# A change to a kernel

A Trainium2 kernel in Tile. Each change is traced through the code before it is run; then its result is given, and at the end why.

## The inputs

From the reference program:

~~~python
kernel_name = 'mk_flamingo_gated_d1_seqx_r4_439fe1'
~~~

The reference program's inputs, by name, type and shape:

~~~text
x: float32 [8, 256, 512]
ctx_2048: float32 [8, 256, 512]
g_xattn: float32 [1]
g_ffn: float32 [1]
L0_xattn_Wq: float32 [1024, 512]
L0_xattn_Wk: float32 [512, 128]
L0_xattn_Wv: float32 [512, 128]
L0_xattn_Wsk: float32 [512, 128]
L0_xattn_Wsv: float32 [512, 128]
L0_xattn_Wo: float32 [512, 512]
L0_ffn_w_router: float32 [512, 128]
L0_ffn_w_gate: float32 [512, 2048]
L0_ffn_w_up: float32 [512, 2048]
L0_ffn_w_down: float32 [256, 512]
L0_ffn_amplitudes: float32 [128, 8, 2]
L0_ffn_expert_scale: float32 [128]
L0_ffn_shared_w_gate: float32 [512, 512]
L0_ffn_shared_w_up: float32 [512, 512]
L0_ffn_shared_w_down: float32 [512, 512]
~~~

## The kernel

This version passes the check below. Lines that stand in the diff are not repeated here, as marked.

~~~python
from contextlib import ExitStack
from itertools import chain
import concourse.bass as bass
import concourse.tile as tile
from concourse import mybir
from concourse._compat import with_exitstack
from concourse.masks import make_identity
F32 = mybir.dt.float32
I32 = mybir.dt.int32
AF = mybir.ActivationFunctionType
ALU = mybir.AluOpType
AX = mybir.AxisListType
P = 128
B, T, HID = 8, 256, 512
NT = T // P
NC = HID // P
H, HK, D = 32, 8, 16
G = H // HK
NPAIR = HK // 2
Q = 32
NB = T // Q
NW = 3
# ... lines 23 to 29 stand in the diff
LN_EPS, EPS = 1e-5, 1e-8
MASKED = 1e32
@with_exitstack
def gated_block(
    ctx: ExitStack,
    tc: tile.TileContext,
    x: bass.AP,
    context_t: bass.AP,
    g_xattn: bass.AP,
    g_ffn: bass.AP,
    wq: bass.AP,
    wk: bass.AP,
    wv: bass.AP,
    wsk: bass.AP,
    wsv: bass.AP,
    wo: bass.AP,
    w_router: bass.AP,
    w_gate: bass.AP,
    w_up: bass.AP,
    w_down: bass.AP,
    amplitudes: bass.AP,
    expert_scale: bass.AP,
    sw_gate: bass.AP,
    sw_up: bass.AP,
    sw_down: bass.AP,
    out: bass.AP,
):
    nc = tc.nc
    const = ctx.enter_context(tc.tile_pool(name="const", bufs=1))
# ... lines 59 to 82 stand in the diff
    for half, eng in enumerate((nc.scalar, nc.sync)):
        eng.dma_start(
            wq_sb[:, half * NC : (half + 1) * NC, :],
            wq[half * HID : (half + 1) * HID].rearrange("(c p) n -> p c n", p=P),
# ... lines 87 to 93 stand in the diff
    nc.gpsimd.memset(neghalf, -0.5)
    def norm(xt, tiles, name):
        n = len(tiles)
        stats = small.tile([P, NT, 6], F32, tag="stats", name=f"st_{name}")
        mv = small.tile([P, NT, 2], F32, tag="mv", name=f"mv_{name}")
        for j, t in enumerate(tiles):
            nc.vector.bn_stats(stats[:, j, :], xt[:, t, :])
            nc.vector.bn_aggr(mv[:, j, :], stats[:, j, :])
        veps = small.tile([P, NT], F32, tag="veps", name=f"ve_{name}")
        nc.vector.tensor_scalar(veps[:, :n], mv[:, :n, 1], LN_EPS, None, op0=ALU.add)
        rstd = small.tile([P, NT], F32, tag="rstd", name=f"rs_{name}")
        nc.gpsimd.tensor_tensor(rstd[:, :n], veps[:, :n], neghalf[:, :n], ALU.pow)
        def normed():
            xns = []
            for j, t in enumerate(tiles):
                xn = two.tile([P, HID], F32, tag="xn", name=f"xn_{name}_{t}")
                nc.vector.tensor_scalar(
                    xn, xt[:, t, :], mv[:, j, 0:1], rstd[:, j : j + 1],
                    op0=ALU.subtract, op1=ALU.mult,
                )
                xns.append(xn)
            return xns
        return normed
    def transposed(dst, src, t, name, bank):
        pt = bank([P, NC, P], f"tr_{name}_{t}")
        for c in range(NC):
            nc.tensor.transpose(pt[:, c, :], src[:, c * P : (c + 1) * P], ident)
        return lambda: nc.scalar.copy(dst[:, :, t * P : (t + 1) * P], pt)
    first_normed = norm(loaded[0][0], range(NT), "a0")()
    rows_i = const.tile([P, 1], I32, tag="rows_i", name="rows_i")
    nc.gpsimd.iota(rows_i, pattern=[[0, 1]], base=0, channel_multiplier=1)
    odd_i = const.tile([P, 1], I32, tag="odd_i", name="odd_i")
    nc.vector.tensor_scalar(
        odd_i, rows_i, D, D.bit_length() - 1, op0=ALU.bitwise_and, op1=ALU.logical_shift_right
    )
    kmask = const.tile([P, 2], F32, tag="kmask", name="kmask")
    nc.vector.tensor_copy(kmask[:, 1:2], odd_i)
# ... lines 131 to 137 stand in the diff
        nc.gpsimd.iota(
            d, pattern=[[-1, NW * Q]], base=WIN, channel_multiplier=1,
            allow_small_or_imprecise_dtypes=True,
        )
        nc.gpsimd.affine_select(
            out=d, in_=d, compare_op=ALU.is_ge, fill=MASKED, base=WIN,
            pattern=[[-1, NW * Q]], channel_multiplier=1,
        )
        nc.gpsimd.affine_select(
            out=d, in_=d, compare_op=ALU.is_ge, fill=MASKED, base=-1,
            pattern=[[1, NW * Q]], channel_multiplier=-1,
        )
        nc.gpsimd.memset(slope[g * Q : (g + 1) * Q, :], 2.0 ** (-8.0 * g / H))
    nbias = const.tile([P, HK, NW * Q], F32, tag="nbias", name="nbias")
    for kv in range(HK):
        nc.gpsimd.tensor_scalar(
            nbias[:, kv], dist, slope, 2.0 ** (-8.0 * G * kv / H), op0=ALU.mult, op1=ALU.mult
        )
    vpad = const.tile([P, NT * 2, (2 * HK + 1) * D], F32, tag="vpad", name="vpad")
    nc.gpsimd.memset(vpad.rearrange("p a n -> p (a n)"), 0.0)
    vbd = const.tile([P, P // Q, NT * 2, HK, 2 * D], F32, tag="vbd", name="vbd")
    gates = const.tile([P, 2], F32, tag="gates", name="gates")
    tg = const.tile([P, 2], F32, tag="tg", name="tg")
    wo_sb = const.tile([P, 2, 2, HID], F32, tag="wo", name="wo")
    mix = const.tile([E, NK], F32, tag="mix", name="mix")
    later = {}
    def other_weights():
        nc.sync.dma_start(gates[:, 0:1], g_xattn.partition_broadcast(P))
        nc.sync.dma_start(gates[:, 1:2], g_ffn.partition_broadcast(P))
        wo_v = wo.rearrange("(c kg r) n -> c r kg n", c=4, kg=4)
        for c in range(4):
            nc.sync.dma_start(
                wo_sb[c * 32 : (c + 1) * 32].rearrange("r kh gp n -> r (kh gp) n"), wo_v[c]
            )
        amp = const.tile([E, NK, 2], F32, tag="amp", name="amp")
# ... lines 173 to 181 stand in the diff
    def coefficients(amp, escale):
        nc.scalar.activation(tg, gates, AF.Tanh)
        psq = const.tile([E, NK, 2], F32, tag="psq", name="psq")
        nc.gpsimd.tensor_tensor(psq, amp, amp, ALU.mult)
        nc.gpsimd.tensor_tensor(mix, psq[:, :, 0], psq[:, :, 1], ALU.add)
        msum = const.tile([E, 1], F32, tag="msum", name="msum")
        nc.vector.tensor_reduce(msum, mix, AX.X, ALU.add)
        nc.vector.tensor_scalar(msum, msum, EPS, None, op0=ALU.add)
        mrec = const.tile([E, 1], F32, tag="mrec", name="mrec")
        nc.vector.reciprocal(mrec, msum)
# ... lines 192 to 216 stand in the diff
        else:
            normed = norm(xt, range(NT), f"a{b}")
            yield 3.0
            xns = normed()
# ... lines 221 to 231 stand in the diff
                nc.tensor.matmul(
                    pk[:, s, :], lhsT=w_sb[:, c, :], rhs=src[:, c, :],
                    start=(c == 0), stop=(c == NC - 1),
                )
            yield AFTER
        for par in range(2):
            for s in range(2):
# ... lines 239 to 247 stand in the diff
                    pq, lhsT=wq_sb[:, c, g * P : (g + 1) * P],
                    rhs=(ctT if c < NC else xnT)[:, c % NC, :],
                    start=(c == 0), stop=(c == 2 * NC - 1),
                )
                if c % NC == NC - 1:
                    yield AFTER
# ... lines 254 to 261 stand in the diff
                for c in range(NC):
                    nc.tensor.matmul(
                        pv[:, t, s, :], lhsT=src[:, c, t * P : (t + 1) * P], rhs=w_sb[:, c, :],
                        start=(c == 0), stop=(c == NC - 1),
                    )
            yield AFTER
        nc.scalar.copy(
# ... lines 269 to 274 stand in the diff
        oT = two.tile([P, 2, 2, T], F32, tag="xo", name=f"oT_{b}")
        groups = [
            (par, qb)
            for t in range(NT)
            for par in range(2)
            for qb in range(t * NB // NT, (t + 1) * NB // NT, 2)
        ]
        def seen(row, qb):
            return row.rearrange("p (s k) -> p s k", s=2)[:, :, max(0, NW - 1 - qb) * Q :]
        def score(i):
            par, qb0 = groups[i]
            scs = [
                ps_sc.tile([P, 2 * COLS + P], F32, tag="sc", name=f"sc_{b}_{i}_{p}")
                for p in range(NPAIR)
            ]
            for j in range(2):
                qb = qb0 + j
                first = max(0, qb - NW + 1)
                for p in range(NPAIR):
                    rows = slice(32 * p, 32 * (p + 1))
                    nc.tensor.matmul(
                        seen(scs[p][:, j * COLS : (j + 1) * COLS], qb),
                        lhsT=qT[rows, qb].rearrange("p g q -> p (g q)"),
                        rhs=kT[rows, par, :, first * Q : (qb + 1) * Q],
                        start=True, stop=True,
                    )
            return scs
        def soften(i, j, p, scs, pr, nmax, den):
            par, qb0 = groups[i]
            part = seen(pr[:, p, :], qb0 + j)
            n = part.shape[2]
            bias = nbias[:, 2 * p + par, NW * Q - n :]
            nc.vector.tensor_tensor_reduce(
                out=part, in0=seen(scs[p][:, j * COLS : (j + 1) * COLS], qb0 + j),
                in1=bass.AP(
                    tensor=bias.tensor, offset=bias.offset,
                    ap=[list(bias.ap[0]), [0, 2], [1, n]],
                ),
                scale=1.0, scalar=3.0e38, op0=ALU.add, op1=ALU.min,
                accum_out=nmax[:, p : p + 1],
            )
            nc.scalar.activation(
                part, part, AF.Exp, bias=nmax[:, p : p + 1], scale=-1.0,
                accum_out=den[:, p : p + 1],
            )
        def divide(i, j, pr, den):
            rden = small.tile([P, NPAIR], F32, tag="rden", name=f"rd_{b}_{i}_{j}")
            nc.vector.reciprocal(rden, den)
            for p in range(NPAIR):
                part = seen(pr[:, p, :], groups[i][1] + j)
                nc.gpsimd.tensor_scalar(
                    part, part, rden[:, p : p + 1], 1.0, op0=ALU.mult, op1=ALU.mult
                )
        def turn(u, pr, pt):
            qb = groups[u // 2][1] + u % 2
            lo = max(0, NW - 1 - qb) * Q
            nc.vector.transpose(
                pt[:, u % 4].rearrange("p c (s k) -> p (c s) k", s=2)[:, :, lo:],
                pr.rearrange("p c (s k) -> p (c s) k", s=2)[:, :, lo:],
            )
        def values(m, s, pt, scs):
            par, qb0 = groups[2 * m]
            kbs = range(max(0, qb0 - NW + 1), qb0 + P // Q)
            for kb in kbs:
                lo, hi = max(kb, qb0) - qb0, min(kb + NW - qb0, P // Q)
                for c in range(NPAIR):
                    for gp in range(2):
                        rows = slice(64 * gp, 64 * (gp + 1))
                        col = (s * NW + NW - 1 - qb0 - lo + kb) * Q
                        at = pt[rows, lo, c, col : col + Q]
                        moving = bass.AP(
                            tensor=at.tensor, offset=at.offset,
                            ap=[list(at.ap[0]), [NPAIR * COLS - Q, hi - lo], [1, Q]],
                        )
                        nc.tensor.matmul(
                            scs[gp][
                                32 * c : 32 * (c + 1), 2 * COLS + lo * Q : 2 * COLS + hi * Q
                            ],
                            lhsT=vbd[
                                rows, kb % (P // Q), kb // (P // Q) * 2 + s, 2 * c + par, :
                            ],
                            rhs=moving,
                            start=(kb == kbs[0] and s == 0),
                            stop=(kb == kbs[-1] and s == 1),
                            skip_group_check=True,
                        )
        def take(m, scs):
            par, qb0 = groups[2 * m]
            for gp in range(2):
                nc.scalar.copy(
                    oT[:, gp, par, qb0 * Q : qb0 * Q + P], scs[gp][:, 2 * COLS :]
                )
        n = len(groups)
        prs, dens, pts = {}, {}, {}
        for u in range(2 * n + 4):
            i, j = divmod(u, 2)
            if u == 1:
                for qd in range(P // Q):
                    for g in range(G):
                        at = D * (1 - g % 2)
                        nc.sync.dma_start(
                            vbd[g * Q : (g + 1) * Q, qd].rearrange("p a k r -> p a (k r)"),
                            vpad[qd * Q : (qd + 1) * Q, :, at : at + 2 * HK * D],
                        )
            m = i // 2 - 1 if i >= 3 and i % 2 else None
            if j == 0:
                if i < n:
                    scs = score(i)
                elif m is not None:
                    scs = [
                        ps_sc.tile([P, 2 * COLS + P], F32, tag="sc", name=f"sc_{b}_{i}_{p}")
                        for p in range(2)
                    ]
            if m is not None:
                values(m, j, pts[m], scs)
            if i < n:
                prs[u] = three.tile([P, NPAIR, COLS], F32, tag="pr", name=f"pr_{b}_{u}")
                nmax = small.tile([P, NPAIR], F32, tag="nmax", name=f"nm_{b}_{u}")
                dens[u] = small.tile([P, NPAIR], F32, tag="den", name=f"dn_{b}_{u}")
            yield 1.0
            for step, ps in enumerate(((0,), (1, 2), (3,))):
                for p in ps:
                    if i < n:
                        soften(i, j, p, scs, prs[u], nmax, dens[u])
                if step == 1 and j == 1 and m is not None:
                    take(m, scs)
                    if m == n // 4 - 1:
                        start(tail(b, 0, oT), 0.37, total=37.0)
                if step == 0 and 0 <= u - 1 < 2 * n:
                    divide((u - 1) // 2, (u - 1) % 2, prs[u - 1], dens.pop(u - 1))
                if step == 2 and 0 <= u - 2 < 2 * n:
                    k = (u - 2) // 4
                    if (u - 2) % 4 == 0:
                        pts[k] = two.tile(
                            [P, P // Q, NPAIR, COLS], F32, tag="pt", name=f"pt_{b}_{k}"
                        )
                    turn(u - 2, prs.pop(u - 2), pts[k])
                if u < 2 * n + 2:
                    yield 1.0 if i < n else 0.5
# ... lines 414 to 425 stand in the diff
                po, lhsT=oT[:, ch // 2, ch % 2, t * P : (t + 1) * P],
                rhs=wo_sb[:, ch % 2, ch // 2, :], start=(ch == 0), stop=(ch == 3),
            )
        yield 4.5
        nc.vector.scalar_tensor_tensor(
# ... lines 431 to 436 stand in the diff
        yield 3.0
# ... lines 438 to 447 stand in the diff
                pl, lhsT=hT[:, c, t * P : (t + 1) * P], rhs=later["wr"][:, c, :],
                start=(c == 0), stop=(c == NC - 1),
            )
# ... lines 451 to 460 stand in the diff
        nc.vector.tensor_scalar(prob[:, :E], prob[:, :E], rden, None, op0=ALU.mult)
        top = small.tile([P, 8], F32, tag="top", name=f"top_{n}")
        nc.vector.max(out=top, in_=prob[:, :E])
        tsum = small.tile([P, 1], F32, tag="tsum", name=f"tsum_{n}")
        nc.vector.tensor_reduce(tsum, top[:, :TOPK], AX.X, ALU.add)
        nc.vector.memset(top[:, TOPK:], -1.0)
        rest = one.tile([P, E + 4], F32, tag="rest", name=f"rest_{n}")
        nc.vector.match_replace(out=rest, in_to_replace=top, in_values=prob, imm_value=0.0)
        sel = rest[:, :E]
        nc.vector.tensor_sub(sel, prob[:, :E], sel)
        nc.vector.tensor_scalar(tsum, tsum, EPS, None, op0=ALU.add)
# ... lines 472 to 589 stand in the diff
        active.append([now[0] if at is None else at, gen, length / total])
    def run(until):
        while active:
            item = min(active, key=lambda a: a[0])
            if item[0] >= until:
                return
            now[0] = item[0]
            cost = next(item[1], None)
            if cost is None:
                active.remove(item)
            else:
                item[0] += cost * item[2]
    with tc.manual_schedule():
        chunks = chain(project(0), project(1))
# ... lines 604 to 610 stand in the diff
                next(chunks, None)
            if k == 24:
                coefficients(*coef_in)
            if at % 2 == 0 and active:
                next(active[0][1], None)
# ... lines 616 to 627 stand in the diff
    "L0_xattn_Wq", "L0_xattn_Wk", "L0_xattn_Wv", "L0_xattn_Wsk", "L0_xattn_Wsv", "L0_xattn_Wo",
    "L0_ffn_w_router", "L0_ffn_w_gate", "L0_ffn_w_up", "L0_ffn_w_down",
    "L0_ffn_amplitudes", "L0_ffn_expert_scale",
    "L0_ffn_shared_w_gate", "L0_ffn_shared_w_up", "L0_ffn_shared_w_down",
]
def kernel(**inputs):
    import numpy as np
    import concourse.bacc as bacc
    from concourse.bass_utils import run_bass_kernel_spmd
    nc = bacc.Bacc("TRN2", target_bir_lowering=False, num_devices=1)
    arrays, args = {}, []
    for name in _INS:
        a = np.asarray(inputs[name])
        if name == "L0_xattn_Wq":
            a = a.reshape(-1, HK, G, D).transpose(0, 2, 1, 3).reshape(a.shape)
        if name == "ctx_2048":
            a = a.transpose(0, 2, 1)
        a = np.ascontiguousarray(a)
        arrays[f"in_{name}"] = a
        args.append(
            nc.dram_tensor(f"in_{name}", a.shape, mybir.dt.from_np(a.dtype), kind="ExternalInput").ap()
        )
    args.append(nc.dram_tensor("out_0", (B, T, HID), F32, kind="ExternalOutput").ap())
    with tile.TileContext(nc) as tc:
        gated_block(tc, *args)
    r = run_bass_kernel_spmd(nc, [arrays], core_ids=[0])
    return r.results[0]["out_0"]
~~~

## The check

Each version is built for the chip and then run in the instruction-level simulator with its race detector on. The run must end, and the outputs must be finite and agree with the reference within bounds. A version can fail by a data race, a semaphore race, a deadlock, NaN or inf, wrong values, a read of memory that it has not written, or a refusal by the build. The simulator fills memory that was never written with NaN and refuses most reads of bytes that still belong to an earlier tile. Tile gives a tile its slot at its first write; tiles of one tag take their slots in the order in which the code first writes them, while other ready work may be reordered; a deadlock over slots is found when the kernel is built. The race detector takes semaphore waits and drains, with what follows from them, as order. Queue order serves between TensorE's matmuls and transposes, except in the row-tile case below; on another engine it does not order a compute instruction's write after an earlier compute instruction's read, whatever the distance. It also counts as data races, when nothing orders them, two engines on one PSUM bank and 32-partition quadrant, reads included; two matmuls from different row tiles of one tiling mode into one bank and quadrant; and two Pool instructions in which different Q7 cores both read or both write the same 16 partitions, the cores being counted from each operand's start partition. A wait on an engine's compute instruction covers its earlier compute instructions. Most reads of SBUF or PSUM bytes last written under another tensor's name are refused, padding included.

## Change 1, to the kernel above

~~~diff
--- before.py
+++ after.py
@@ -23,7 +23,6 @@
 WIN = 64
 COLS = 2 * NW * Q
 NK, I = 8, 256
-NK2 = NK // 2
 E, TOPK = 128, 4
 SI = 512
 NSI = SI // P
@@ -59,24 +58,40 @@
     one = ctx.enter_context(tc.tile_pool(name="one", bufs=1))
     two = ctx.enter_context(tc.tile_pool(name="two", bufs=2))
     three = ctx.enter_context(tc.tile_pool(name="three", bufs=3))
+    four = ctx.enter_context(tc.tile_pool(name="four", bufs=4))
     small = ctx.enter_context(tc.tile_pool(name="small", bufs=4))
     PS = bass.MemoryType.PSUM
     ps_sc = ctx.enter_context(tc.tile_pool(name="ps_sc", bufs=4, space=PS))
-    ps_pj = ctx.enter_context(tc.tile_pool(name="ps_pj", bufs=1, space=PS))
-    ps_tl = ctx.enter_context(tc.tile_pool(name="ps_tl", bufs=1, space=PS))
-    ps_gu = ctx.enter_context(tc.tile_pool(name="ps_gu", bufs=2, space=PS))
+    ps_one = ctx.enter_context(tc.tile_pool(name="ps_one", bufs=1, space=PS))
+    ps_gu = ctx.enter_context(tc.tile_pool(name="ps_gu", bufs=1, space=PS))
+    sums = ctx.enter_context(
+        tc.tile_pool(name="sums", bufs=1, space=bass.MemoryType.DRAM)
+    )
+    pair = [ps_gu.tile([P, 2, T], F32, tag=f"pair{j}", name=f"pair{j}") for j in range(2)]
+    seeded = ps_gu.tile([P, 2, T], F32, tag="seeded", name="seeded")
+    turns = [0]
+    def next_pair():
+        turns[0] += 1
+        return pair[turns[0] % 2]
+    held = [False]
+    def hold():
+        while held[0]:
+            yield 0.4
+        held[0] = True
     loaded = {}
     def load(b):
         xt = three.tile([P, NT, HID], F32, tag="x", name=f"x_{b}")
-        ctT = two.tile([P, NC, T], F32, tag="ctT", name=f"ctT_{b}")
         nc.sync.dma_start(xt, x[b].rearrange("(t p) d -> p t d", p=P))
+        return xt
+    def load_context(b):
+        ctT = one.tile([P, NC, T], F32, tag="ctT", name=f"ctT_{b}")
         nc.sync.dma_start(ctT, context_t[b].rearrange("(c p) t -> p c t", p=P))
-        loaded[b] = xt, ctT
+        return ctT
     def weight(src, rows, cols, name, eng):
         t = const.tile([P, rows // P, cols], F32, tag=name, name=name)
         eng.dma_start(t, src.rearrange("(c p) n -> p c n", p=P))
         return t
-    load(0)
+    loaded[0] = load(0), load_context(0)
     wsk_sb = weight(wsk, HID, HK * D, "wsk", nc.scalar)
     wk_sb = weight(wk, HID, HK * D, "wk", nc.scalar)
     wq_sb = const.tile([P, 2 * NC, HID], F32, tag="wq", name="wq")
@@ -87,7 +102,7 @@
         )
     wsv_sb = weight(wsv, HID, HK * D, "wsv", nc.scalar)
     wv_sb = weight(wv, HID, HK * D, "wv", nc.sync)
-    load(1)
+    x_1 = load(1)
     ident = const.tile([P, P], F32, tag="ident", name="ident")
     make_identity(nc, ident)
     neghalf = const.tile([P, NT], F32, tag="neghalf", name="neghalf")
@@ -131,7 +146,7 @@
     nc.vector.tensor_scalar(
         kmask[:, 0:1], kmask[:, 1:2], -1.0, 1.0, op0=ALU.mult, op1=ALU.add
     )
-    dist = const.tile([P, NW * Q], F32, tag="dist", name="dist")
+    dist = three.tile([P, NPAIR, COLS], F32, tag="pr", name="dist")[:, 0, : NW * Q]
     slope = const.tile([P, 1], F32, tag="slope", name="slope")
     for g in range(G):
         d = dist[g * Q : (g + 1) * Q, :]
@@ -173,9 +188,11 @@
         nc.sync.dma_start(amp, amplitudes)
         escale = const.tile([E, 1], F32, tag="escale", name="escale")
         nc.sync.dma_start(escale, expert_scale.rearrange("(e o) -> e o", o=1))
+        loaded[1] = x_1, load_context(1)
         later["wr"] = weight(w_router, HID, E, "wr", nc.sync)
-        load_gu(0)
-        load_gu(1)
+        for i in range(2):
+            for g in range(1, 5):
+                load_gu(i, g)
         later["wd"] = weight(w_down, I, HID, "wd", nc.sync)
         later["sd"] = weight(sw_down, SI, HID, "sd", nc.sync)
         return amp, escale
@@ -192,25 +209,63 @@
         nc.vector.tensor_scalar(mix, mix, mrec, escale, op0=ALU.mult, op1=ALU.mult)
         nc.vector.tensor_scalar(mix, mix, 0.5, None, op0=ALU.mult)
     wgu = {}
-    PIECES = NK2 + 1
-    def load_gu(i):
-        if i >= B * PIECES:
+    PIECES = NK + 2
+    HALF = HID // 2
+    scratch = {
+        (k, g): sums.tile(
+            [P, 1 if g == 3 else 2, 2, I], F32, tag=f"s{k}_{g}", name=f"s{k}_{g}"
+        )
+        for k in range(NK)
+        for g in range(1, 5)
+    }
+    def load_gu(i, g):
+        b, k = divmod(i, PIECES)
+        if b >= B or (k >= NK and g > 2):
             return
-        k2 = i % PIECES
-        for name, routed, shared in (("wg", w_gate, sw_gate), ("wu", w_up, sw_up)):
-            t = two.tile([P, NC, 2 * I], F32, tag=name, name=f"{name}_{i}")
-            src = routed[:, k2 * 2 * I : (k2 + 1) * 2 * I] if k2 < NK2 else shared
-            nc.sync.dma_start(t, src.rearrange("(c p) n -> p c n", p=P))
-            wgu[name, i] = t
+        t = two.tile(
+            [P, 1 if g == 3 else 2, 2, I], F32, tag=f"w{g}", name=f"w{g}_{i}"
+        )
+        wgu[i, g] = t
+        if k >= NK:
+            src = (sw_gate if g == 1 else sw_up)[:, (k - NK) * I : (k - NK + 1) * I]
+            nc.sync.dma_start(
+                t.rearrange("p a c n -> p (a c) n"), src.rearrange("(c p) n -> p c n", p=P)
+            )
+        elif b == 0:
+            src = (w_gate, w_gate, w_up, w_up)[g - 1]
+            rows = slice(HALF, HID) if g in (2, 4) else slice(0, HALF)
+            nc.sync.dma_start(
+                t[:, 0], src[rows, k * I : (k + 1) * I].rearrange("(c p) n -> p c n", p=P)
+            )
+        else:
+            nc.sync.dma_start(t, scratch[k, g])
+    def after(i, g):
+        b, k = divmod(i, PIECES)
+        if g < 3:
+            load_gu(i + 2, g)
+        else:
+            load_gu(i + 2 if k < NK - 2 else (b + 1) * PIECES + k - NK + 2, g)
     AFTER, BEFORE = 2.0, 1.6
     projected = {}
     def project(b):
+        def own():
+            if b > 1:
+                yield from hold()
         def bank(shape, name):
-            pool, tag = (ps_gu, "gu") if b < 2 else (ps_pj, "pj")
-            return pool.tile(shape, F32, tag=tag, name=name)
+            if b > 1:
+                return ps_one.tile(shape, F32, tag="one", name=name)
+            flat = next_pair().rearrange("p a n -> p (a n)")
+            if len(shape) == 2:
+                return flat[:, : shape[1]]
+            if len(shape) == 3:
+                return flat.rearrange("p (a n) -> p a n", a=shape[1])
+            return flat.rearrange("p (a b n) -> p a b n", a=shape[1], b=shape[2])
+        def free():
+            if b > 1:
+                held[0] = False
         if b > 1:
-            load(b)
-            yield 24.0
+            loaded[b] = load(b), load_context(b)
+            yield 16.0
         xt, ctT = loaded[b]
         if b == 0:
             xns = first_normed
@@ -221,11 +276,14 @@
             yield 3.0
         xnT = two.tile([P, NC, T], F32, tag="xo", name=f"xnT_{b}")
         for t in range(NT):
+            yield from own()
             evict = transposed(xnT, xns[t], t, f"x{b}", bank)
             yield AFTER
             evict()
+            free()
             yield BEFORE
         kT = two.tile([P, 2, 2, T], F32, tag="kT", name=f"kT_{b}")
+        yield from own()
         pk = bank([P, 2, T], f"pk_{b}")
         for s, (w_sb, src) in enumerate(((wsk_sb, ctT), (wk_sb, xnT))):
             for c in range(NC):
@@ -239,9 +297,11 @@
                 nc.scalar.activation(
                     kT[:, par, s, :], pk[:, s, :], AF.Copy, scale=kmask[:, par : par + 1],
                 )
+        free()
         yield BEFORE
         qT = two.tile([P, NB, G, Q], F32, tag="qT", name=f"qT_{b}")
         for g in range(G):
+            yield from own()
             pq = bank([P, T], f"pq_{b}_{g}")
             for c in range(2 * NC):
                 nc.tensor.matmul(
@@ -254,8 +314,10 @@
             nc.scalar.activation(
                 qT[:, :, g, :], pq.rearrange("p (b q) -> p b q", q=Q), AF.Copy, scale=-0.25
             )
+            free()
             yield BEFORE
         projected[b] = kT, qT
+        yield from own()
         pv = bank([P, NT, 2, HK * D], f"pv_{b}")
         for t in range(NT):
             for s, (w_sb, src) in enumerate(((wsv_sb, ctT), (wv_sb, xnT))):
@@ -269,6 +331,7 @@
             vpad[:, :, D:].rearrange("p a (k r) -> p a k r", r=2 * D)[:, :, :, :D],
             pv.rearrange("p t s (k d) -> p (t s) k d", d=D),
         )
+        free()
         yield BEFORE
     def attention(b):
         kT, qT = projected.pop(b)
@@ -414,12 +477,23 @@
         start(tail(b, 1, oT), 0.37 if b > 0 else 0.30, total=37.0)
         yield 0.1
     hTs, coef = {}, {}
+    sides = {}
+    def token_sums(b, hT):
+        sT = one.tile([P, 4, NC // 2, P], F32, tag="sT", name=f"sT_{b}")
+        a11, a12 = hT[:, : NC // 2, :P], hT[:, NC // 2 :, :P]
+        a21, a22 = hT[:, : NC // 2, P:], hT[:, NC // 2 :, P:]
+        nc.vector.tensor_add(sT[:, 0], a21, a22)
+        nc.vector.tensor_sub(sT[:, 1], sT[:, 0], a11)
+        nc.vector.tensor_sub(sT[:, 2], a11, a21)
+        nc.vector.tensor_sub(sT[:, 3], a12, sT[:, 1])
+        return sT
     def tail(b, t, oT):
         def bank(shape, name):
-            return ps_tl.tile(shape, F32, tag="tl", name=name)
+            return ps_one.tile(shape, F32, tag="one", name=name)
         n = f"{b}_{t}"
         xt, _ = loaded[b]
         yield 2.0
+        yield from hold()
         po = bank([P, HID], f"po_{n}")
         for ch in range(4):
             nc.tensor.matmul(
@@ -431,6 +505,7 @@
             out=xt[:, t, :], in0=po, scalar=tg[:, 0:1], in1=xt[:, t, :],
             op0=ALU.mult, op1=ALU.add,
         )
+        held[0] = False
         normed = norm(xt, [t], f"f{b}")
         yield 2.5
         (xn,) = normed()
@@ -438,10 +513,15 @@
         if t == 0:
             hTs[b] = two.tile([P, NC, T], F32, tag="hT", name=f"hT_{b}")
         hT = hTs[b]
+        yield from hold()
         evict = transposed(hT, xn, t, f"f{b}", bank)
-        yield 3.0
+        yield 2.5
         evict()
+        held[0] = False
         yield 1.5
+        if t == NT - 1 and b > 0:
+            sides[b] = token_sums(b, hT)
+        yield from hold()
         pl = bank([P, E], f"pl_{n}")
         for c in range(NC):
             nc.tensor.matmul(
@@ -451,10 +531,11 @@
         yield 3.5
         nmax = small.tile([P, 1], F32, tag="rnm", name=f"rnm_{n}")
         nc.vector.tensor_reduce(nmax, pl, AX.X, ALU.max, negate=True)
-        prob = two.tile([P, E + 4], F32, tag="prob", name=f"prob_{n}")
+        prob = one.tile([P, E + 4], F32, tag="prob", name=f"prob_{n}")
         nc.gpsimd.memset(prob[:, E:], -1.0)
         den = small.tile([P, 1], F32, tag="rdn", name=f"rdn_{n}")
         nc.scalar.activation(prob[:, :E], pl, AF.Exp, bias=nmax, scale=1.0, accum_out=den)
+        held[0] = False
         yield 2.5
         rden = small.tile([P, 1], F32, tag="rrd", name=f"rrd_{n}")
         nc.vector.reciprocal(rden, den)
@@ -472,118 +553,228 @@
         rts = small.tile([P, 1], F32, tag="rts", name=f"rts_{n}")
         nc.vector.reciprocal(rts, tsum)
         yield 4.0
+        yield from hold()
         pst = bank([P, P], f"pst_{n}")
         nc.tensor.transpose(pst, sel, ident)
-        yield 3.0
+        yield 2.5
         selT = one.tile([P, P], F32, tag="selT", name=f"selT_{n}")
         nc.scalar.copy(selT, pst)
+        held[0] = False
         yield 1.5
+        yield from hold()
         pc = bank([P, NK], f"pc_{n}")
         nc.tensor.matmul(pc, lhsT=selT, rhs=mix, start=True, stop=True)
-        yield 3.0
+        yield 2.5
         cf = small.tile([P, NK], F32, tag="cf", name=f"cf_{n}")
         nc.vector.tensor_scalar(cf, pc, rts, None, op0=ALU.mult)
+        held[0] = False
         coef[b, t] = cf
         yield 0.0
+    def silu2(gate, name):
+        th = four.tile([P, I], F32, tag="th", name=name)
+        nc.scalar.activation(th, gate, AF.Tanh, scale=0.5)
+        nc.vector.scalar_tensor_tensor(
+            out=th, in0=th, scalar=1.0, in1=gate, op0=ALU.add, op1=ALU.mult
+        )
+        return th
     def feed_forward(b):
         hT = hTs[b]
         xt, _ = loaded.pop(b)
-        late = None
         mixed = [one.tile([P, I], F32, tag=f"mixed{t}", name=f"mixed_{b}_{t}") for t in range(NT)]
-        order = [(0, 0), (1, 0), (0, 1), (1, 1), (2, 0), (2, 1), (3, 0), (3, 1)]
-        for k2, t in order:
-            i = b * PIECES + k2
-            n = f"{b}_{t}_{k2}"
-            gate = ps_gu.tile([P, 2 * I], F32, tag="gu", name=f"gu_{n}_0")
-            up = None
-            for name in ("wg", "wu"):
-                w_sb = wgu[name, i]
-                if name == "wu":
-                    up = ps_gu.tile([P, 2 * I], F32, tag="gu", name=f"gu_{n}_1")
+        ths, ups, todo = {}, {}, []
+        def mix_in(k, t):
+            th = ths.pop((k, t))
+            cf = coef[b, t][:, k : k + 1]
+            if k == 0:
+                nc.gpsimd.tensor_scalar(mixed[t], th, cf, None, op0=ALU.mult)
+            else:
+                nc.gpsimd.scalar_tensor_tensor(
+                    out=mixed[t], in0=th, scalar=cf, in1=mixed[t], op0=ALU.mult, op1=ALU.add
+                )
+        def plain(k, t):
+            i = b * PIECES + k
+            w = [wgu[i, g] for g in range(1, 5)]
+            pg = next_pair()
+            for j, (lower, upper) in enumerate(((w[0], w[1]), (w[2], w[3]))):
                 for c in range(NC):
                     nc.tensor.matmul(
-                        gate if up is None else up, lhsT=hT[:, c, t * P : (t + 1) * P],
-                        rhs=w_sb[:, c, :], start=(c == 0), stop=(c == NC - 1),
+                        pg[:, j, :], lhsT=hT[:, c, t * P : (t + 1) * P],
+                        rhs=(lower if c < NC // 2 else upper)[:, 0, c % (NC // 2), :],
+                        start=(c == 0), stop=(c == NC - 1),
                     )
-                if name == "wg":
-                    if late is not None:
-                        late()
-                        late = None
-                    yield 3.5
-            th = two.tile([P, 2 * I], F32, tag="th", name=f"th_{n}")
-            nc.scalar.activation(th, gate, AF.Tanh, scale=0.5)
+            def act():
+                th = ths[k, t] = silu2(pg[:, 0, :], f"th_{b}_{t}_{k}")
+                nc.vector.tensor_mul(th, th, pg[:, 1, :])
+            todo.append(act)
+        def weight_sums(k):
+            w = [wgu[k, g] for g in range(1, 5)]
+            nc.gpsimd.tensor_sub(w[0][:, 1], w[2][:, 0], w[0][:, 0])
+            nc.gpsimd.tensor_sub(w[1][:, 1], w[3][:, 0], w[0][:, 1])
+            nc.gpsimd.tensor_sub(w[3][:, 1], w[1][:, 0], w[1][:, 1])
+            for g in (1, 2, 4):
+                nc.sync.dma_start(scratch[k, g], w[g - 1])
+        def last_sum(k):
+            w = [wgu[k, g] for g in range(1, 5)]
+            nc.gpsimd.tensor_sub(w[2][:, 0], w[3][:, 0], w[2][:, 0])
+            nc.sync.dma_start(scratch[k, 3], w[2])
+        if b == 0:
+            order = [(0, 0), (1, 0), (0, 1), (1, 1)]
+            order += [(k, t) for k in range(2, NK) for t in range(NT)]
+            for k, t in order:
+                plain(k, t)
+                while len(todo) > 1:
+                    todo.pop(0)()
+                while len(ths) > 3:
+                    mix_in(*next(iter(ths)))
+                if t == 0:
+                    weight_sums(k)
+                yield 3.46
+                if t == 1:
+                    last_sum(k)
+                    for g in range(1, 5):
+                        after(k, g)
+            todo.pop()()
+        else:
+            sT = sides.pop(b)
+            lower, upper = range(NC // 2), range(NC // 2, NC)
+            sides_of = {
+                1: [hT[:, c, :P] for c in lower],
+                2: [hT[:, c, :P] for c in upper],
+                3: [sT[:, 3, c, :] for c in lower],
+                4: [hT[:, c, P:] for c in upper],
+                5: [sT[:, 0, c, :] for c in lower],
+                6: [sT[:, 1, c, :] for c in lower],
+                7: [sT[:, 2, c, :] for c in lower],
+            }
+            weights_of = {1: (1, 0), 5: (1, 1), 2: (2, 0), 6: (2, 1), 7: (3, 0), 3: (4, 0), 4: (4, 1)}
+            banks, us = {}, {}
+            def product(k, m, dst, first=False):
+                g, j = weights_of[m]
+                w = wgu[b * PIECES + k, g]
+                for c in range(NC // 2):
+                    nc.tensor.matmul(
+                        dst, lhsT=sides_of[m][c], rhs=w[:, j, c, :],
+                        start=(first and c == 0), stop=(c == NC // 2 - 1),
+                        skip_group_check=True,
+                    )
+            def one_and_five(k):
+                banks[k] = next_pair()
+                product(k, 1, banks[k][:, 0, :], first=True)
+                product(k, 5, banks[k][:, 1, :])
+                after(b * PIECES + k, 1)
+            def seed(k):
+                nc.scalar.copy(seeded[:, k % 2, :], banks[k][:, 0, :])
+                ups[k] = three.tile([P, I], F32, tag="up", name=f"up_{b}_1_{k}")
+                nc.scalar.copy(ups[k], banks[k][:, 1, :])
+            def two_and_six(k):
+                product(k, 2, banks[k][:, 0, :])
+                product(k, 6, seeded[:, k % 2, :])
+                after(b * PIECES + k, 2)
+            def first_gate(k):
+                us[k] = two.tile([P, I], F32, tag="u", name=f"u_{b}_{k}")
+                nc.scalar.copy(us[k], seeded[:, k % 2, :])
+                ths[k, 0] = silu2(banks[k][:, 0, :], f"th_{b}_0_{k}")
+            def seven(k):
+                product(k, 7, seeded[:, k % 2, :])
+                after(b * PIECES + k, 3)
+            def second_up(k):
+                nc.vector.tensor_add(ups[k], ups[k], seeded[:, k % 2, :])
+            def three_and_four(k):
+                product(k, 3, banks[k][:, 1, :])
+                product(k, 4, seeded[:, k % 2, :])
+                after(b * PIECES + k, 4)
+            def rest(k):
+                up = three.tile([P, I], F32, tag="up", name=f"up_{b}_0_{k}")
+                nc.vector.tensor_add(up, us.pop(k), banks.pop(k)[:, 1, :])
+                ths[k, 1] = silu2(seeded[:, k % 2, :], f"th_{b}_1_{k}")
+                nc.vector.tensor_mul(ths[k, 0], ths[k, 0], up)
+                nc.vector.tensor_mul(ths[k, 1], ths[k, 1], ups.pop(k))
+            for k in range(NK):
+                one_and_five(k)
+                if k > 1:
+                    for t in range(NT):
+                        mix_in(k - 2, t)
+                yield 1.73
+                seed(k)
+                if k > 0:
+                    seven(k - 1)
+                    yield 0.86
+                    second_up(k - 1)
+                two_and_six(k)
+                yield 1.73
+                first_gate(k)
+                if k > 0:
+                    three_and_four(k - 1)
+                    yield 1.73
+                    rest(k - 1)
+        i = b * PIECES + NK
+        shT = one.tile([P, NSI, T], F32, tag="shT", name=f"shT_{b}")
+        def act(ic, pg):
+            th = silu2(pg[:, 0, :], f"sth_{b}_{ic}")
             nc.vector.scalar_tensor_tensor(
-                out=th, in0=th, scalar=1.0, in1=gate, op0=ALU.add, op1=ALU.mult
-            )
-            def late(t=t, k2=k2, th=th, up=up):
-                nc.vector.tensor_mul(th, th, up)
-                for j in range(2):
-                    k = 2 * k2 + j
-                    part, cf = th[:, j * I : (j + 1) * I], coef[b, t][:, k : k + 1]
-                    if k == 0:
-                        nc.vector.tensor_scalar(mixed[t], part, cf, None, op0=ALU.mult)
-                    else:
-                        nc.vector.scalar_tensor_tensor(
-                            out=mixed[t], in0=part, scalar=cf, in1=mixed[t],
-                            op0=ALU.mult, op1=ALU.add,
-                        )
-            if t == 1:
-                load_gu(i + 2)
-            yield 3.5
-        i = b * PIECES + NK2
-        shT = one.tile([P, NSI, T], F32, tag="shT", name=f"shT_{b}")
-        mTs, pm = [], None
+                out=shT[:, ic, :], in0=th, scalar=0.5, in1=pg[:, 1, :],
+                op0=ALU.mult, op1=ALU.mult,
+            )
+        last = None
         for ic in range(NSI):
-            pg = ps_gu.tile([P, 2, T], F32, tag="gu", name=f"ps_{b}_{ic}")
-            for j, name in enumerate(("wg", "wu")):
+            pg = next_pair()
+            for j in range(2):
+                w = wgu[i + ic // 2, j + 1].rearrange("p a c n -> p (a c) n")
                 for c in range(NC):
                     nc.tensor.matmul(
-                        pg[:, j, :], lhsT=wgu[name, i][:, c, ic * P : (ic + 1) * P],
+                        pg[:, j, :], lhsT=w[:, c, ic % 2 * P : (ic % 2 + 1) * P],
                         rhs=hT[:, c, :], start=(c == 0), stop=(c == NC - 1),
                     )
-            late()
-            def late(ic=ic, pg=pg):
-                th = two.tile([P, 2 * I], F32, tag="th", name=f"sth_{b}_{ic}")
-                nc.scalar.activation(th[:, :T], pg[:, 0, :], AF.Tanh, scale=0.5)
-                nc.vector.scalar_tensor_tensor(
-                    out=th[:, :T], in0=th[:, :T], scalar=1.0, in1=pg[:, 0, :],
-                    op0=ALU.add, op1=ALU.mult,
+                if ic == 0 and b > 0:
+                    if j == 0:
+                        for t in range(NT):
+                            mix_in(NK - 2, t)
+                        yield 1.73
+                        seven(NK - 1)
+                        yield 0.86
+                        second_up(NK - 1)
+                    else:
+                        yield 1.73
+                        three_and_four(NK - 1)
+                        yield 1.73
+                        rest(NK - 1)
+            if ic % 2:
+                for g in range(1, 3):
+                    after(i + ic // 2, g)
+            if last is not None:
+                act(*last)
+            last = ic, pg
+            if ic < 2:
+                for kt in list(ths):
+                    mix_in(*kt)
+            yield 3.46 if ic > 0 or b == 0 else 0.0
+            if ic == 2:
+                yield from hold()
+                pm = ps_one.tile([P, NT, 2, P], F32, tag="one", name=f"pm_{b}")
+                for t in range(NT):
+                    for j in range(2):
+                        nc.tensor.transpose(
+                            pm[:, t, j, :], mixed[t][:, j * P : (j + 1) * P], ident
+                        )
+        mT = one.tile([P, NT, 2, P], F32, tag="mT", name=f"mT_{b}")
+        nc.scalar.copy(mT, pm)
+        held[0] = False
+        act(*last)
+        for t in range(NT):
+            po = next_pair().rearrange("p a n -> p (a n)")
+            inner = [(shT[:, ic, t * P : (t + 1) * P], later["sd"][:, ic, :]) for ic in range(NSI)]
+            inner[2:2] = [(mT[:, t, j, :], later["wd"][:, j, :]) for j in range(2)]
+            for j, (lhsT, rhs) in enumerate(inner):
+                nc.tensor.matmul(
+                    po, lhsT=lhsT, rhs=rhs, start=(j == 0), stop=(j == len(inner) - 1)
                 )
-                nc.vector.scalar_tensor_tensor(
-                    out=shT[:, ic, :], in0=th[:, :T], scalar=0.5, in1=pg[:, 1, :],
-                    op0=ALU.mult, op1=ALU.mult,
-                )
-            if pm is not None:
-                mTs.append(one.tile([P, 2, P], F32, tag=f"mT{t}", name=f"mT_{b}_{t}"))
-                nc.scalar.copy(mTs[t], pm)
-                pm = None
-            yield 3.5
-            t = ic - (NSI - NT) + 1
-            if 0 <= t < NT:
-                pm = ps_pj.tile([P, 2, P], F32, tag="pj", name=f"pm_{b}_{t}")
-                for j in range(2):
-                    nc.tensor.transpose(pm[:, j, :], mixed[t][:, j * P : (j + 1) * P], ident)
-        late()
-        load_gu(i + 2)
-        for t in range(NT):
-            n = f"{b}_{t}"
-            po = ps_gu.tile([P, HID], F32, tag="gu", name=f"pd_{n}")
-            for j in range(2):
-                nc.tensor.matmul(
-                    po, lhsT=mTs[t][:, j, :], rhs=later["wd"][:, j, :],
-                    start=(j == 0), stop=False,
-                )
-            for ic in range(NSI):
-                nc.tensor.matmul(
-                    po, lhsT=shT[:, ic, t * P : (t + 1) * P], rhs=later["sd"][:, ic, :],
-                    start=False, stop=(ic == NSI - 1),
-                )
-            yield 5.0
+            yield 5.2
             nc.vector.scalar_tensor_tensor(
                 out=xt[:, t, :], in0=po, scalar=tg[:, 1:2], in1=xt[:, t, :],
                 op0=ALU.mult, op1=ALU.add,
             )
             nc.sync.dma_start(out[b, t * P : (t + 1) * P, :], xt[:, t, :])
+    EARLY = -0.12
     active = []
     now = [0.0]
     def start(gen, length, at=None, total=8.0):
@@ -604,7 +795,11 @@
         while 0 not in projected:
             next(chunks)
         coef_in = other_weights()
-        now[0] = -0.11
+        nc.tensor.matmul(
+            seeded.rearrange("p a n -> p (a n)"), lhsT=ident, rhs=wq_sb[:, 0, :],
+            start=True, stop=True,
+        )
+        now[0] = EARLY - 0.01
         for k, _ in enumerate(attention(0)):
             slot, at = divmod(k, 4)
             if at == 0 or (at == 2 and slot < 9):
@@ -616,12 +811,13 @@
         for _ in chunks:
             pass
         for b in range(B):
+            if b + 1 < B:
+                run(b + EARLY)
+                start(attention(b + 1), 0.86, at=b + EARLY, total=71.0)
             run(float(b) if b > 0 else -0.1)
-            start(feed_forward(b), b + 1.0 - now[0], total=80.5)
-            if b + 1 < B:
-                start(attention(b + 1), 0.90, at=b + 0.01, total=71.0)
+            start(feed_forward(b), b + 1.0 - now[0], total=73.0)
             if b + 2 < B:
-                start(project(b + 2), 0.73, at=b + 0.005, total=71.0)
+                start(project(b + 2), 0.70, at=b + 0.005, total=63.0)
         run(float(B + 1))
 _INS = [
     "x", "ctx_2048", "g_xattn", "g_ffn",
~~~

### Trace

1. Hunks in order.
 - `NK2` is dropped. PSUM pools become `ps_sc` 4, `ps_one` 1, and `pair0`, `pair1`, `seeded`.
 - DRAM pool `sums` is new, as are the `hold()` lock and the `next_pair()` counter.
 - `ctT` drops to one slot; `x` keeps three.
 - `dist` moves into tag `pr`.
 - Weights are split into tags `w1`..`w4`, two slots each, with `scratch` in DRAM.
 - `project` and `tail` take the lock.
 - `token_sums` is new. `prob` has one slot.
 - `feed_forward` has plain products for b = 0 and seven products for b > 0.
 - A matmul now starts `seeded`; `EARLY` and the lengths and totals change.

2. PSUM: an `sc` tile is 2·192+128 = 512 fp32, one bank, so 4+1+3 = 8 banks. It fits exactly.

3. Is the seven-product algebra right?
 - Weights: T1 = b12−b11, T2 = b22−T1, `w[3][:, 1]` = b21−T2, T3 = b22−b12.
 - Sides: S1 = a21+a22, S2 = S1−a11, S3 = a11−a21, S4 = a12−S2.
 - Outputs: P1+P2 is gate 0, P1+P6+P5+P3 is up 0, P1+P6+P7+P4 is gate 1, P1+P6+P7+P5 is up 1.
 - `first_gate`, `rest` and `second_up` form exactly these.

4. Do the written-bits serve? Product 1 starts the bank, so product 5 finds clear bits in the other half and overwrites. `seeded` is filled by ScalarE, and the Trainium skill's PSUM page says such writes leave the bits alone and a later matmul adds where they are set. The `ident` matmul over all 512 columns set them, and nothing starts that bank again. The numbers hold.

5. Slots of `th` (4): b = 0 keeps at most 3 in `ths` before an `act`, so 4 at most. For b > 0 the peak is 3. `up` peaks at 3 of 3, `u` at 2 of 2. `dist` is released by the `nbias` ops before the fourth `pr` tile. These close.

6. Weight slots: `after(k, g)` follows the last emitted use, and `last_sum(k)` precedes it. For k = 6, `w3` and `w4` go to piece 10; for k = 8, `w1` and `w2` do. The order per tag is monotone. `scratch[0, 3]` is stored before it is read.

7. `ctT`, one slot: `while 0 not in projected` stops at the first `yield AFTER` of the pv loop. So `load_context(1)` is issued before the t = 1 matmuls that read `ctT_0`. Is that a cycle? The SP DMA waits for PE, and the t = 1 matmuls need `ctT_0`, `xnT`, `wsv_sb`, `wv_sb` and a pair bank, nothing behind that DMA. By engine queues no cycle is shown, although the issue is inverted.

8. The rest relies on `start` and `run` keeping generators apart, so costs must be summed. `feed_forward(b)` is started with length b+1−now and `total=73.0`.
 - b > 0: k = 0 gives 3.46, seven trips of 6.05 give 42.35, ic = 0 gives 6.05, three times 3.46 gives 10.38, and two times 5.2 gives 10.4. The sum is 72.64.
 - b = 0: 16 times 3.46 is 55.36, four times 3.46 is 13.84, plus 10.4. The sum is 79.6, above 73. The removed code summed to 8·7+4·3.5+10 = 80 against `total=80.5`.

9. Times for b = 0: it starts at about −0.1, with 1.1/73 = 0.01507 per unit.
 - Cost 69.2 is time 0.943: `po` for t = 0 is drawn.
 - Cost 74.4 is 1.021: residual of t = 0, and `po` for t = 1.
 - Cost 79.6 is 1.10: residual of t = 1 and `nc.sync.dma_start(out[b, ...], xt[:, t, :])`.
 - Waits in `hold` only push these later. `run(1.0)` returns with this generator unfinished.

10. What starts meanwhile? At b = 1, `start(project(b + 2), 0.70, at=b + 0.005, ...)` runs `project(3)` at 1.005, whose first act is `load(3)`, writing `x_3`. Tag `x` has three slots, held by `x_0`, `x_1`, `x_2`.
 - `x_1` and `x_2` are still needed.
 - `x_0` is read by the residuals at 1.021 and 1.10 and by the output DMAs after them.
 - `x_3` must therefore wait for the release of `x_0`, which includes an output DMA issued later.
 - Both are `nc.sync` DMAs. Under `tc.manual_schedule()`, taken as keeping each queue's issue order, the load stands ahead of the store that would free its slot. That is a cycle over slots.

11. Could the same happen for b > 0? The slack is 0.36 units, and one wait in `hold` costs 0.4. The lock is sought near b+0.805. `tail(b+1, 1)` starts at b+0.74 and holds the lock for 4.5 units from about b+0.76 or later, so it reaches b+0.805 or beyond. Two waits put the last store past b+1.005, where the next load sits. The inversion is possible there too.

12. A second consequence, if the builder could move the store ahead: the pair counter. `po` of t = 0 takes X. `feed_forward(1)` takes Y for k = 0 at 1.0, `po` of t = 1 takes X at 1.021, and k = 1 takes Y at 1+3.46/73 = 1.047. Trip k = 1 issues `one_and_five(1)` with a start before `three_and_four(0)` and `rest(0)` read P5 of k = 0 in `banks[0][:, 1]`. Both then use Y, and the values are wrong. Should waits delay the `po` of t = 1 beyond 1.047, k = 1 takes X before the t = 0 residual reads it, which is wrong as well.

13. Other timings: `tail(0, 1)` evicts `hT` at about −0.012 and `plain(0, 1)` reads it at about −0.003, which is narrow but ordered. `token_sums(b+1)` falls near b+0.90, after `three_and_four(7)` of b near 0.7.

14. Weighing: the b = 0 overrun is certain from the printed yields. It leads first to the slot cycle between the load of `x_3` and the late store of `x_0`, met when the kernel is built. Wrong values through the shared pair bank are second, should the build get through. The forecast is a deadlock.

Verdict before the run: it deadlocks (chance of passing: 10 in 100).

### Result

The version was refused by the build.

~~~text
ValueError: I-1542: Engine Pool is invalid for TensorScalarPtr instruction. Must be DVE. A scalar_tensor_tensor runs only on the Vector engine (DVE), and the compiler refuses the program. Use nc.vector.scalar_tensor_tensor
  line 815, in gated_block: run(b + EARLY)
  line 788, in run: cost = next(item[1], None)
  line 628, in feed_forward: mix_in(*next(iter(ths)))
  line 591, in mix_in: nc.gpsimd.scalar_tensor_tensor(
~~~

## Why change 1 failed

Another version passed the same check. Against the failing version (the hunks that bear on the fault; 3 others are left out):

~~~diff
--- before.py
+++ after.py
@@ -264,6 +264,8 @@
             if b > 1:
                 held[0] = False
         if b > 1:
+            while b > 2 and b - 3 not in stored:
+                yield 0.5
             loaded[b] = load(b), load_context(b)
             yield 16.0
         xt, ctT = loaded[b]
@@ -570,6 +572,7 @@
         held[0] = False
         coef[b, t] = cf
         yield 0.0
+    stored = set()
     def silu2(gate, name):
         th = four.tile([P, I], F32, tag="th", name=name)
         nc.scalar.activation(th, gate, AF.Tanh, scale=0.5)
@@ -578,6 +581,8 @@
         )
         return th
     def feed_forward(b):
+        while b > 0 and b - 1 not in stored:
+            yield 0.2
         hT = hTs[b]
         xt, _ = loaded.pop(b)
         mixed = [one.tile([P, I], F32, tag=f"mixed{t}", name=f"mixed_{b}_{t}") for t in range(NT)]
@@ -586,9 +591,9 @@
             th = ths.pop((k, t))
             cf = coef[b, t][:, k : k + 1]
             if k == 0:
-                nc.gpsimd.tensor_scalar(mixed[t], th, cf, None, op0=ALU.mult)
+                nc.vector.tensor_scalar(mixed[t], th, cf, None, op0=ALU.mult)
             else:
-                nc.gpsimd.scalar_tensor_tensor(
+                nc.vector.scalar_tensor_tensor(
                     out=mixed[t], in0=th, scalar=cf, in1=mixed[t], op0=ALU.mult, op1=ALU.add
                 )
         def plain(k, t):
@@ -774,7 +779,8 @@
                 op0=ALU.mult, op1=ALU.add,
             )
             nc.sync.dma_start(out[b, t * P : (t + 1) * P, :], xt[:, t, :])
-    EARLY = -0.12
+        stored.add(b)
+    EARLY = -0.15
     active = []
     now = [0.0]
     def start(gen, length, at=None, total=8.0):
@@ -815,9 +821,9 @@
                 run(b + EARLY)
                 start(attention(b + 1), 0.86, at=b + EARLY, total=71.0)
             run(float(b) if b > 0 else -0.1)
-            start(feed_forward(b), b + 1.0 - now[0], total=73.0)
+            start(feed_forward(b), b + 1.0 - now[0], total=73.2 if b > 0 else 80.6)
             if b + 2 < B:
-                start(project(b + 2), 0.70, at=b + 0.005, total=63.0)
+                start(project(b + 2), 0.62, at=b + 0.01, total=60.0)
         run(float(B + 1))
 _INS = [
     "x", "ctx_2048", "g_xattn", "g_ffn",
~~~

The fault is an illegal engine for an opcode. `mix_in` moved the mixing from `nc.vector` to Pool, and its `else` branch issues `nc.gpsimd.scalar_tensor_tensor(...)`. The message gives the rule: this instruction runs only on the Vector engine.

In `feed_forward(0)`, `while len(todo) > 1` keeps one act back, so the fifth trip is the first to leave four entries in `ths`. It calls `mix_in(0, 0)`, which takes the `k == 0` branch, `nc.gpsimd.tensor_scalar`, and raises nothing. The sixth trip, `plain(2, 1)`, again reaches four and calls `mix_in(1, 0)`. That takes the `else` branch, and the builder raises.

At about 0.015 time units per unit of cost, this trip falls near 0.16. That lies inside the `run(b + EARLY)` call for b = 1, which runs to 0.88, in agreement with the message's call stack.

The repair changes both calls in `mix_in` to `nc.vector`. The second change removes the refusal and cures it, since the operands and arithmetic stay the same. The first was not what the message refused, and the kernel already used a Pool `tensor_scalar` with a per-partition operand for `nbias`.

On a chip. The build refuses this version, so no program exists and nothing reaches a chip.

The trace in hindsight. No step checked engine legality. Step 1 reduced the hunk to "plain products for b = 0 and seven products for b > 0", and step 5 counted `th` slots around `mix_in` without looking at its engine. The removed lines had `nc.vector.scalar_tensor_tensor`, and every other printed use is on `nc.vector`. The printed Pool arithmetic was `tensor_scalar` and `tensor_tensor`. That made the new opcode on Pool the item to question.

Step 14 called the slot cycle the first failure. The refusal comes at the sixth trip, long before `project(3)` starts. The sums in step 8 recount correctly (79.6 and 72.64), so the overrun in schedule was real, but the deadlock in step 10 and the wrong values in step 12 were not run. The passing version has neither inversion: it uses `80.6` for b = 0, and it makes both `project` and `feed_forward` wait on `stored`, which is filled after the last output store.

To carry over. When a change moves elementwise work from the Vector engine to Pool, check each opcode separately for legality on Pool. An accepted `tensor_scalar` there says nothing about `scalar_tensor_tensor`, which the builder refuses.
